# A change to a kernel

A Trainium2 kernel in raw Bass. Each change is traced through the code before it is run; then its result is given, and at the end why.

## The inputs

From the reference program:

~~~python
kernel_name = 'mk_seq_preln_d1_jaxref_r8_da4def'
_drawn_inputs = setup_inputs
def setup_inputs(seed: int=0):
    np.random.seed(seed)
    _w = jnp.asarray
    def _L0_attn_setup():
        import jax, jax.numpy as jnp
        import numpy as np
        DIM = 128
        DIM_HEAD = 64
        HEADS = DIM // DIM_HEAD
        WINDOW = 32
        EPS = 1e-05
        def _rotate_half(x):
            x1, x2 = jnp.split(x, 2, axis=-1)
            return jnp.concatenate((-x2, x1), axis=-1)
        key = jax.random.key(seed)
        k0, k1, k2 = jax.random.split(key, 3)
        B, T = (2, 256)
        x = jax.random.normal(k0, (B, T, DIM), dtype=jnp.float32)
        ln_w = jnp.ones((DIM,), dtype=jnp.float32)
        ln_b = jnp.zeros((DIM,), dtype=jnp.float32)
        w_qkv = jax.random.normal(k1, (3 * DIM, DIM), dtype=jnp.float32) * (1.0 / np.sqrt(DIM))
        w_out = jax.random.normal(k2, (DIM, DIM), dtype=jnp.float32) * (1.0 / np.sqrt(DIM))
        return {'x': x, 'ln_w': ln_w, 'ln_b': ln_b, 'w_qkv': w_qkv, 'w_out': w_out}
    _L0_attn_in = _L0_attn_setup()
    def _L0_ffn_setup():
        import jax, jax.numpy as jnp
        import numpy as np
        E, H, I, K = (8, 128, 256, 2)
        B, S = (4, 256)
        key = jax.random.key(seed)
        k1, k2, k3, k4 = jax.random.split(key, 4)
        x = jax.random.normal(k1, (B, S, H), dtype=jnp.float32)
        router_w = jax.random.uniform(k2, (E, H), dtype=jnp.float32, minval=-1.0, maxval=1.0) / np.sqrt(H).astype(np.float32)
        w13 = jax.random.normal(k3, (E, H, 2 * I), dtype=jnp.float32) * 0.02
        w2 = jax.random.normal(k4, (E, I, H), dtype=jnp.float32) * 0.02
        return {'x': x, 'router_w': router_w, 'w13': w13, 'w2': w2}
    _L0_ffn_in = _L0_ffn_setup()
    _d = {'L0_attn_x': _L0_attn_in['x'], 'L0_attn_ln_w': _L0_attn_in['ln_w'], 'L0_attn_ln_b': _L0_attn_in['ln_b'], 'L0_attn_w_qkv': _L0_attn_in['w_qkv'], 'L0_attn_w_out': _L0_attn_in['w_out'], 'L0_ffn_router_w': _L0_ffn_in['router_w'], 'L0_ffn_w13': _L0_ffn_in['w13'], 'L0_ffn_w2': _L0_ffn_in['w2']}
    _x0 = _d['L0_attn_x']
    _d['L0_attn_x'] = jax.random.normal(jax.random.fold_in(jax.random.key(seed), 1), (4, 1024, 128), dtype=_x0.dtype)
    del _x0
    return _d
def setup_inputs(seed=0):
    import zlib
    import numpy as np
    out = dict(_drawn_inputs(seed))
    spreads = {'L0_attn_ln_w': (1.0, 0.2), 'L0_attn_ln_b': (0.0, 0.1)}
    factors = {'L0_ffn_router_w': 8.0, 'L0_ffn_w13': 8.0, 'L0_ffn_w2': 8.0}
    for name, (base, spread) in spreads.items():
        noise = np.random.default_rng([zlib.crc32(name.encode()), seed]).standard_normal(out[name].shape)
        drawn = base * np.exp(spread * noise) if base else spread * noise
        out[name] = jnp.asarray(drawn.astype(out[name].dtype))
    for name, factor in factors.items():
        out[name] = (out[name] * factor).astype(out[name].dtype)
    return out
~~~

## The kernel

This version passes the check below.

~~~python
import numpy as np
import concourse.bass as bass
from concourse import mybir
from contextlib import ExitStack
BATCH, SEQ, DIM = 4, 1024, 128
HEADS, HEAD, BLOCK = 2, 64, 32
EXPERTS, HIDDEN = 8, 256
P = 128
HALF = 512
TPH = HALF // P
TPB = SEQ // P
HALVES = BATCH * SEQ // HALF
TOKENS = BATCH * SEQ
REGION = TOKENS + P
MOE_TILES = 2 * TOKENS // P + EXPERTS - 1
ROW = DIM + 2
NOWHERE = 4 * TOKENS
WEIGHTS, CONSTS = 8 * 16, 5 * 16
EPS = 1e-5
MASKED = -1e30
def program(nc, x, ln_w, ln_b, w_qk_t, w_rot_t, w_v_in, w_out_t, router_t, w13, w2, cos, sin, ident_in,
            small_in, row_in, squares_in, out):
    F32, F32R, BF16, I32 = mybir.dt.float32, mybir.dt.float32r, mybir.dt.bfloat16, mybir.dt.int32
    ACT, ALU, AX = mybir.ActivationFunctionType, mybir.AluOpType, mybir.AxisListType
    E = EXPERTS
    expert_rows = nc.dram_tensor("expert_rows", [E * REGION + P, ROW], F32).ap()
    results = nc.dram_tensor("results", [2 * TOKENS, DIM], F32).ap()
    ctx = ExitStack()
    with ctx:
        def sb(name, shape, dt=F32):
            return ctx.enter_context(nc.sbuf_tensor(name, shape, dt))
        def sem(name):
            return ctx.enter_context(nc.semaphore(name))
        ident = sb("ident", [P, P])
        squares = sb("squares", [P, 4 * P])
        squares_bf = sb("squares_bf", [P, 4, P], BF16)
        ident_bf = squares_bf[:, 0, :]
        before_bf = squares_bf[:, 1, :]
        ones_bf = squares_bf[:, 2, :]
        mask_bf = squares_bf[:, 3, :].rearrange("p (a c) -> p a c", a=2)
        small = sb("small", [P, 2 * E])
        rows = sb("rows", [1, E * E + MOE_TILES * E + MOE_TILES])
        lnw = sb("lnw", [P, 1])
        lnb = sb("lnb", [P, 1])
        w_qk = sb("w_qk", [P, 2 * DIM])
        w_v = sb("w_v", [P, DIM])
        w_vo = sb("w_vo", [P, HEADS, DIM])
        w_rot = sb("w_rot", [P, 2 * DIM])
        w_o = sb("w_o", [P, DIM])
        w_r = sb("w_r", [P, E])
        w13_split = sb("w13_split", [P, E, 2, 2 * HIDDEN], F32R)
        w2_sb = sb("w2_sb", [P, E, 2, DIM])
        cos_sb = sb("cos_sb", [P, SEQ])
        sin_sb = sb("sin_sb", [P, SEQ])
        pad_rows = sb("pad_rows", [P, ROW])
        minus_half = sb("minus_half", [P, TPB])
        x_t = sb("x_t", [P, TPB, DIM])
        stat1 = sb("stat1", [P, TPB, 6])
        mv1 = sb("mv1", [P, TPB, 2])
        co = sb("co", [P, 9, TPB])
        var12, r12, m_r12, y_bias, var1, r1, m_r1, s_scale, s_bias = (co[:, n, :] for n in range(9))
        y_n = sb("y_n", [P, TPB, DIM])
        s_t = sb("s_t", [P, TPB, DIM])
        xn_t = sb("xn_t", [P, BLOCK + SEQ])
        q_t = sb("q_t", [P, SEQ])
        k_t = sb("k_t", [P, BLOCK + SEQ])
        rope = sb("rope", [P, 4, HALF])
        vo = sb("vo", [P, 2, TPH, HEADS, DIM])
        prob = sb("prob", [P, HEADS * TPH, 64])
        prob_t = sb("prob_t", [P, HEADS * TPH, 2, P])
        smax = sb("smax", [P, HEADS * TPH])
        ssum = sb("ssum", [P, HEADS * TPH])
        srec = sb("srec", [P, HEADS * TPH])
        x2 = sb("x2", [P, 2, TPH, DIM])
        x2_all = sb("x2_all", [P, TOKENS // P, DIM])
        stat2 = sb("stat2", [P, TPH, 6])
        mv2 = sb("mv2", [P, TPH, 2])
        ve2 = sb("ve2", [P, TPH])
        r2 = sb("r2", [P, TPH])
        rowbuf = sb("rowbuf", [P, 2, 2, TPH, ROW])
        x3_t = sb("x3_t", [P, HALF])
        slots = sb("slots", [P, 2, 2, TPH], I32)
        lg = sb("lg", [P, TPH, E])
        ex = sb("ex", [P, TPH, E])
        t8 = [sb(f"t8_{n}", [P, TPH, E]) for n in range(8)]
        t1 = [sb(f"t1_{n}", [P, TPH]) for n in range(10)]
        base = sb("base", [P, E])
        slot_f = sb("slot_f", [P, 2, TPH])
        chosen = sb("chosen", [P, TPH, E], BF16)
        run = sb("run", [P, E])
        tb = [sb(f"tb_{n}", [1, E]) for n in range(5)]
        tb_i = sb("tb_i", [1, 2, E], I32)
        tbe = sb("tbe", [1, E, E])
        tbj = [sb(f"tbj_{n}", [1, MOE_TILES, E]) for n in range(2)]
        tj = [sb(f"tj_{n}", [1, MOE_TILES]) for n in range(3)]
        pad_at = sb("pad_at", [1, E], I32)
        tile_row = sb("tile_row", [1, MOE_TILES], I32)
        tile_exp = sb("tile_exp", [1, MOE_TILES], I32)
        XB = 8
        xg = sb("xg", [P, XB, ROW])
        xg_t = sb("xg_t", [P, 2, 2, P], F32R)
        gate = sb("gate", [P, 2, HIDDEN])
        hid = sb("hid", [P, 2, HIDDEN])
        hid_t = sb("hid_t", [P, 2, 2, P])
        y_sb = sb("y_sb", [P, XB, DIM])
        res = sb("res", [P, BATCH, TPB, 2, DIM])
        w13_sb = res[:].rearrange("p b t k d -> p (b t k d)")[:, 0:E * 2 * HIDDEN].rearrange("p (e n) -> p e n", e=E)
        ps = ctx.enter_context(nc.psum_tensor("ps", [P, 8, 512], F32))
        names = """waited x2_free weights consts w_loaded w_high w_split low_ready x_loaded x_used ln1_var y_coef ln1_coef yn_ready s_ready xT_mm xT_ev q_mm k_mm
            q_read k_read q_ready k_ready values_mm0 values_mm1 values_ev0 values_ev1 sc_mm sc_max sc_sub sc_exp sc_tr
            vo_mm ao_mm x2_ready ln2_var ln2_coef x3_ready x3_copied place_ready x3T_mm x3T_ev lg_mm lg_sub
            lg_exp chosen_ready pos_mm slots_ready x2_stored0 x2_stored1 scattered
            row_2_ready pool_chain pads_known tables padded zeroed halo squares_ready
            g_mm g_silu h_ready hT_mm hT_ev y_mm y_ev
            gT_mm gT_ev
            half_summed summed out_stored  pads_ready""".split()
        S = {n: sem(n) for n in names}
        x2_stored = [S["x2_stored0"], S["x2_stored1"]]
        values_mm = [S["values_mm0"], S["values_mm1"]]
        values_ev = [S["values_ev0"], S["values_ev1"]]
        xg_loaded = [sem(f"xg_loaded{n}") for n in range(XB)]
        y_stored = [sem(f"y_stored{n}") for n in range(XB)]
        res_loaded = [sem(f"res_loaded{b}") for b in range(BATCH)]
        def wait_apart(eng, semaphore, value):
            eng.wait_ge(semaphore, value)
            eng.sem_inc(S["waited"], 1)
        class Chain:
            def __init__(self, eng, name, length):
                self.eng, self.n = eng, length
                self.sems = [sem(f"{name}{k}") for k in range(length)]
            def turn(self, count):
                assert self.n == len(self.sems), (self.n, len(self.sems))
                self.count, self.n = count, 0
            def did(self, ins):
                ins.then_inc(self.sems[self.n], 1)
            def due(self, apart=False):
                (wait_apart if apart else type(self.eng).wait_ge)(self.eng, self.sems[self.n], self.count)
                self.n += 1
            def link(self, ins, apart=False):
                self.did(ins)
                self.due(apart)
        def kept(eng, count):
            return count if isinstance(count, int) else eng.snap(count)
        def read_table(eng, table, start, count, largest):
            _, values = nc.values_load_multi_w_load_instructions(
                table[0:1, bass.ds(start, count)], engines=[eng.engine], min_val=0, max_val=largest,
                skip_runtime_bounds_check_because="the table's entries are clamped when it is made")
            return values
        def run_halves(eng, front, step):
            def two(i, first, last):
                c1, c2 = kept(eng, i + 1), kept(eng, i + 2)
                step(i, 0, None if first else kept(eng, i), c1, c2)
                step(i + 1, 1, c1, c2, None if last else kept(eng, i + 3))
            front(0, 0, 1)
            two(0, True, False)
            with eng.Fori(1, BATCH - 1) as c:
                two(c * 2, False, False)
            two(HALVES - 2, False, True)
        def last_pair(i):
            return isinstance(i, int) and i >= HALVES - 2
        x_h = x.rearrange("b (t p) d -> b p t d", p=P)
        res_h = results.rearrange("(b t p k) d -> b p t k d", t=TPB, p=P, k=2)
        out_h = out.rearrange("b (t p) d -> b p t d", p=P)
        block = ctx.enter_context(nc.Block())
        @block.sync
        def _(sp):
            sp.dma_start(x_t[:], x_h[0]).then_inc(S["x_loaded"], 16)
            for dst, src in ((ident, ident_in), (w_v, w_v_in), (w_o, w_out_t), (lnw, ln_w), (lnb, ln_b),
                             (w_qk, w_qk_t), (w_rot, w_rot_t), (w_r, router_t)):
                sp.dma_start(dst[:], src).then_inc(S["weights"], 16)
            for dst, src in ((cos_sb, cos), (sin_sb, sin), (squares, squares_in), (small, small_in), (rows, row_in)):
                sp.dma_start(dst[:], src).then_inc(S["consts"], 16)
            sp.dma_start(w13_sb, w13.rearrange("e p n -> p e n")).then_inc(S["w_loaded"], 16)
            sp.dma_start(w2_sb[:], w2.rearrange("e (c p) n -> p e c n", p=P)).then_inc(S["w_loaded"], 16)
            def store_x2(i, h, n):
                sp.wait_ge(S["x2_ready"], n)
                sp.dma_start(x2_all[:, bass.ds(i * TPH, TPH), :], x2[:, h]).then_inc(x2_stored[h], 16)
                sp.wait_ge(x2_stored[h], i // 2 * 16 + 16)
                sp.sem_inc(S["x2_free"], 1)
            def step(i, h, n0, n, n1):
                if h == 0 and not last_pair(i):
                    sp.wait_ge(S["x_used"], (i // 2 + 1) * 2)
                    sp.dma_start(x_t[:], x_h[bass.ds(i // 2 + 1, 1)].rearrange("b p t d -> p (b t) d"))\
                        .then_inc(S["x_loaded"], 16)
                store_x2(i, h, n)
            run_halves(sp, lambda i, h, n: None, step)
            sp.wait_ge(S["pads_known"], 1)
            sp.wait_ge(S["pads_ready"], 3)
            for at in read_table(sp, pad_at, 0, E, (E - 1) * REGION + TOKENS):
                sp.dma_start(expert_rows[bass.ds(at, P), :], pad_rows[:]).then_inc(S["padded"], 16)
            sp.dma_start(expert_rows[E * REGION:E * REGION + P, :], pad_rows[:]).then_inc(S["padded"], 16)
            sp.wait_ge(S["tables"], 1)
            first_rows = read_table(sp, tile_row, 0, XB, E * REGION)
            sp.wait_ge(S["scattered"], HALVES * 2 * TPH * 16)
            sp.wait_ge(S["padded"], 16 * (E + 1))
            def load_rows(at, n):
                sp.dma_start(xg[:, n, :], expert_rows[bass.ds(at, P), :]).then_inc(xg_loaded[n], 16)
            for n, at in enumerate(first_rows):
                load_rows(at, n)
            with sp.Fori(1, MOE_TILES // XB) as m:
                for n, at in enumerate(read_table(sp, tile_row, m * XB, XB, E * REGION)):
                    sp.wait_ge(y_stored[n], m * 16)
                    load_rows(at, n)
            full = MOE_TILES // XB
            for n, at in enumerate(read_table(sp, tile_row, full * XB, MOE_TILES - full * XB, E * REGION)):
                sp.wait_ge(y_stored[n], full * 16)
                load_rows(at, n)
            for n in range(XB):
                sp.wait_ge(y_stored[n], 16 * len(range(n, MOE_TILES, XB)))
            for b in range(BATCH):
                sp.dma_start(res[:, b], res_h[b]).then_inc(res_loaded[b], 16)
            for b in range(BATCH):
                for part in range(2):
                    sp.wait_ge(S["summed"], 2 * b + part + 1)
                    t = slice(part * TPH, (part + 1) * TPH)
                    sp.dma_start(out_h[b][:, t, :], x2_all[:, b * TPB + part * TPH:b * TPB + (part + 1) * TPH, :])\
                        .then_inc(S["out_stored"], 16)
            sp.wait_ge(S["out_stored"], 16 * 2 * BATCH)
        @block.gpsimd
        def _(pool):
            pool.memset(minus_half[:], -0.5).then_inc(S["pool_chain"], 1)
            pool.memset(prob_t[:], 0.0).then_inc(S["zeroed"], 1)
            pool.memset(run[:], 0.0).then_inc(S["zeroed"], 1)
            for k in range(2):
                for h in range(2):
                    pool.iota(rowbuf[:, h, k, :, DIM:DIM + 1].bitcast(I32), pattern=[[2 * P, TPH], [0, 1]],
                              base=2 * (h * HALF) + k - 2 * SEQ, channel_multiplier=2).then_inc(S["pool_chain"], 1)
            pool.wait_ge(S["pool_chain"], 5)
            pool.memset(pad_rows[:, 0:DIM], 0.0).then_inc(S["pads_ready"], 1)
            pool.memset(pad_rows[:, DIM + 1:ROW], 0.0).then_inc(S["pads_ready"], 1)
            pool.iota(pad_rows[:, DIM:DIM + 1].bitcast(I32), pattern=[[0, 1]], base=NOWHERE,
                      channel_multiplier=0).then_inc(S["pads_ready"], 1)
            ln1 = Chain(pool, "roots1_link", 7)
            ln2 = Chain(pool, "roots2_link", 1)
            def roots1(n_b):
                ln1.turn(n_b)
                var, mean = mv1[:, :, 1], mv1[:, :, 0]
                wait_apart(pool, S["ln1_var"], n_b)
                ln1.did(pool.tensor_scalar(var12, var, 1.0 + EPS, EPS * EPS, ALU.mult, ALU.add))
                ln1.due(apart=True)
                ln1.link(pool.tensor_tensor(r12, var12, minus_half[:], ALU.pow), apart=True)
                ln1.link(pool.tensor_tensor(m_r12, mean, r12, ALU.mult), apart=True)
                pool.tensor_scalar(y_bias, m_r12, -1.0, None, ALU.mult).then_inc(S["y_coef"], 1)
                ln1.link(pool.tensor_scalar(var1, var, EPS, None, ALU.add), apart=True)
                ln1.link(pool.tensor_tensor(r1, var1, minus_half[:], ALU.pow), apart=True)
                ln1.link(pool.tensor_tensor(m_r1, mean, r1, ALU.mult), apart=True)
                ln1.link(pool.tensor_scalar(s_scale, r1, 1.0, None, ALU.add), apart=True)
                pool.tensor_scalar(s_bias, m_r1, -1.0, None, ALU.mult).then_inc(S["ln1_coef"], 1)
            def rotate_q(h, n):
                wait_apart(pool, S["q_read"], n)
                pool.tensor_tensor(q_t[:, h * HALF:(h + 1) * HALF], rope[:, 0, :], rope[:, 1, :],
                                   ALU.add).then_inc(S["q_ready"], 1)
            def step(i, h, n0, n, n1):
                ln2.turn(n)
                wait_apart(pool, S["ln2_var"], n)
                ln2.link(pool.tensor_scalar(ve2[:], mv2[:, :, 1], EPS, None, ALU.add), apart=True)
                pool.tensor_tensor(r2[:], ve2[:], minus_half[:, 0:TPH], ALU.pow).then_inc(S["ln2_coef"], 1)
                if n1 is not None:
                    rotate_q(1 - h, n1)
                if h == 0 and not last_pair(i):
                    roots1(kept(pool, i // 2 + 2))
                if n0 is not None:
                    dispatch(1 - h, n0)
                place = rowbuf[:, h, :, :, DIM:DIM + 1].bitcast(I32).rearrange("p k t o -> p (k t) o")
                pool.tensor_scalar(place, place, 2.0 * SEQ, None, ALU.add).then_inc(S["place_ready"], 1)
                if n0 is not None:
                    wait_apart(pool, S["scattered"], 2 * TPH * 16 * i)
            def dispatch(h, n):
                wait_apart(pool, S["place_ready"], n)
                wait_apart(pool, S["x3_ready"], n)
                wait_apart(pool, S["x3_copied"], n)
                wait_apart(pool, S["slots_ready"], n)
                for k in range(2):
                    for t in range(TPH):
                        pool.indirect_dma_start(
                            expert_rows[:, :], bass.IndirectOffsetOnAxis(ap=slots[:, h, k, t:t + 1], axis=0),
                            rowbuf[:, h, k, t, :], None).then_inc(S["scattered"], 16)
            roots1(1)
            run_halves(pool, lambda i, h, n: rotate_q(h, n), step)
            dispatch(1, HALVES)
            def store(n):
                pool.indirect_dma_start(
                    results[:, :], bass.IndirectOffsetOnAxis(ap=xg[:, n, DIM:DIM + 1].bitcast(I32), axis=0),
                    y_sb[:, n, :], None, bounds_check=2 * TOKENS - 1, oob_is_err=False).then_inc(y_stored[n], 16)
            with pool.Fori(0, MOE_TILES // XB) as m:
                for n in range(XB):
                    wait_apart(pool, S["y_ev"], m * XB + n + 1)
                    store(n)
            for j in range(MOE_TILES // XB * XB, MOE_TILES):
                pool.wait_ge(S["y_ev"], j + 1)
                store(j % XB)
        @block.tensor
        def _(pe):
            mm, tr = pe.matmul, pe.transpose
            def transpose_x(h, n):
                pe.wait_ge(S["yn_ready"], n)
                for t in range(TPH):
                    last = tr(ps[:, 0, t * P:(t + 1) * P], y_n[:, h * TPH + t, :], ident[:])
                last.then_inc(S["xT_mm"], 1)
            def project(h, c, done):
                xt = xn_t[:, BLOCK + h * HALF:BLOCK + (h + 1) * HALF]
                mm(ps[:, 2 + 2 * c, :], w_qk[:, c * DIM:(c + 1) * DIM], xt, start=True, stop=True)
                mm(ps[:, 3 + 2 * c, :], w_rot[:, c * DIM:(c + 1) * DIM], xt, start=True, stop=True).then_inc(done, 1)
            def project_v(h, s, n):
                pe.wait_ge(S["k_read" if s else "q_read"], n)
                for t in range(TPH):
                    at = (BLOCK if s == 0 else 0) + h * HALF + t * P
                    last = mm(ps[:, 2 + 2 * s + t // 2, t % 2 * 2 * DIM:(t % 2 + 1) * 2 * DIM],
                              xn_t[:, at:at + P], w_vo[:].rearrange("p a d -> p (a d)"), start=True, stop=True)
                last.then_inc(values_mm[s], 1)
            def scores(i, h, n):
                pe.wait_ge(S["q_ready"], n)
                pe.wait_ge(S["k_ready"], n)
                for a in range(HEADS):
                    first = 1 if h == 0 else 0
                    if first:
                        mm(ps[:, a, 0:64], ident_bf, mask_bf[:, 0, :], start=True, stop=True)
                    mm(ps[:, a, 64 * first:64 * TPH], ident_bf,
                       mask_bf[:, 1:2, :].to_broadcast([P, TPH - first, 64]), start=not first, stop=True,
                       skip_group_check=True)
                for t in range(TPH):
                    for g in range(P // BLOCK):
                        at = h * HALF + t * P + g * BLOCK
                        for a in range(HEADS):
                            last = mm(ps[g * BLOCK:(g + 1) * BLOCK, a, t * 64:(t + 1) * 64],
                                      q_t[a * HEAD:(a + 1) * HEAD, at:at + BLOCK],
                                      k_t[a * HEAD:(a + 1) * HEAD, at:at + 2 * BLOCK],
                                      start=False, stop=True, skip_group_check=True)
                last.then_inc(S["sc_mm"], 1)
            def values(i, h, n):
                pe.wait_ge(S["sc_tr"], n)
                for t in range(TPH):
                    for a in range(HEADS):
                        for s in range(2):
                            last = mm(ps[:, 1, t * P:(t + 1) * P], prob_t[:, a * TPH + t, 1 - s, :],
                                      vo[:, s, t, a, :], start=(a == 0 and s == 0), stop=(a == 1 and s == 1))
                last.then_inc(S["ao_mm"], 1)
            def transpose_x3(h, n):
                pe.wait_ge(S["x3_ready"], n)
                for t in range(TPH):
                    last = tr(ps[:, 6, t * P:(t + 1) * P], rowbuf[:, h, 0, t, 0:DIM], ident[:])
                last.then_inc(S["x3T_mm"], 1)
            def logits(n):
                pe.wait_ge(S["x3T_ev"], n)
                for t in range(TPH):
                    last = mm(ps[:, 7, t * E:(t + 1) * E], x3_t[:, t * P:(t + 1) * P], w_r[:], start=True, stop=True)
                last.then_inc(S["lg_mm"], 1)
            def positions(n):
                pe.wait_ge(S["chosen_ready"], n)
                mm(ps[:, 7, 64:64 + TPH * E], before_bf, chosen[:].rearrange("p t e -> p (t e)"),
                   start=True, stop=True, skip_group_check=True)
                for t in range(TPH - 1):
                    later = TPH - 1 - t
                    mm(ps[:, 7, 64 + (t + 1) * E:64 + TPH * E], ones_bf,
                       chosen[:, t:t + 1, :].to_broadcast([P, later, E]), start=False, stop=True,
                       skip_group_check=True)
                for t in range(TPH):
                    last = mm(ps[:, 7, 64 + TPH * E:64 + (TPH + 1) * E], ones_bf, chosen[:, t, :],
                              start=False, stop=True, skip_group_check=True)
                last.then_inc(S["pos_mm"], 1)
            def front(i, h, n):
                transpose_x(h, n)
                pe.wait_ge(S["xT_ev"], n)
                project(h, 0, S["q_mm"])
                project(h, 1, S["k_mm"])
                project_v(h, 0, n)
                pe.wait_ge(S["squares_ready"], 1)
                scores(i, h, n)
                project_v(h, 1, n)
            def step(i, h, n0, n, n1):
                if n1 is not None:
                    transpose_x(1 - h, n1)
                pe.wait_ge(values_ev[1], n)
                values(i, h, n)
                if n1 is not None:
                    pe.wait_ge(S["xT_ev"], n1)
                    project(1 - h, 0, S["q_mm"])
                    project(1 - h, 1, S["k_mm"])
                if n0 is not None:
                    positions(n0)
                if n1 is not None:
                    project_v(1 - h, 0, n1)
                    scores(i + 1, 1 - h, n1)
                transpose_x3(h, n)
                logits(n)
                if n1 is not None:
                    project_v(1 - h, 1, n1)
            pe.wait_ge(S["weights"], WEIGHTS)
            for a in range(HEADS):
                d = slice(a * HEAD, (a + 1) * HEAD)
                last = mm(ps[:, 4 + a, 0:DIM], w_v[d, :], w_o[d, :], start=True, stop=True)
            last.then_inc(S["vo_mm"], 1)
            pe.wait_ge(S["halo"], 3)
            pe.wait_ge(S["zeroed"], 2)
            run_halves(pe, front, step)
            positions(HALVES)
            def rows_t(j, n, p):
                pe.wait_ge(xg_loaded[n], (j // XB + 1) * 16)
                tr(ps[:, 2 + p, 0:P], xg[:, n, 0:DIM], ident[:]).then_inc(S["gT_mm"], 1)
            def hidden(j, p, e):
                pe.wait_ge(S["low_ready"], j + 1)
                mm(ps[:, p, :], xg_t[:, p, 0, :], w13_split[:, bass.ds(e, 1), 1, :], start=True, stop=False)
                mm(ps[:, p, :], xg_t[:, p, 0, :], w13_split[:, bass.ds(e, 1), 0, :], start=False, stop=False)
                mm(ps[:, p, :], xg_t[:, p, 1, :], w13_split[:, bass.ds(e, 1), 0, :], start=False, stop=True)\
                    .then_inc(S["g_mm"], 1)
            def hidden_t(j, p):
                pe.wait_ge(S["h_ready"], j + 1)
                for c in range(2):
                    last = tr(ps[:, 4 + p, c * P:(c + 1) * P], hid[:, p, c * P:(c + 1) * P], ident[:])
                last.then_inc(S["hT_mm"], 1)
            def result(j, p, e):
                pe.wait_ge(S["hT_ev"], j + 1)
                for c in range(2):
                    last = mm(ps[:, 6 + p, 0:DIM], hid_t[:, p, c, :], w2_sb[:, bass.ds(e, 1), c, :],
                              start=(c == 0), stop=(c == 1))
                last.then_inc(S["y_mm"], 1)
            pe.wait_ge(S["w_loaded"], 32)
            pe.wait_ge(S["w_split"], 1)
            pe.wait_ge(S["tables"], 1)
            first = 2 + XB
            e = read_table(pe, tile_exp, 0, first, E - 1)
            rows_t(0, 0, 0)
            rows_t(1, 1, 1)
            hidden(0, 0, e[0])
            rows_t(2, 2, 0)
            hidden(1, 1, e[1])
            hidden_t(0, 0)
            def tile_turn(j, n, p, loaded, e, e_result):
                if loaded is not None:
                    pe.wait_ge(xg_loaded[n], loaded * 16)
                    tr(ps[:, 3 - p, 0:P], xg[:, n, 0:DIM], ident[:]).then_inc(S["gT_mm"], 1)
                hidden(j, p, e)
                hidden_t(j - 1, 1 - p)
                result(j - 2, p, e_result)
            for j in range(2, first):
                tile_turn(j, (j + 1) % XB, j % 2, (j + 1) // XB + 1, e[j], e[j - 2])
            full = (MOE_TILES - first) // XB
            with pe.Fori(0, full) as m:
                e = read_table(pe, tile_exp, m * XB + first - 2, XB + 2, E - 1)
                for n in range(XB):
                    tile_turn(m * XB + first + n, (first + n + 1) % XB, n % 2, m + (first + n + 1) // XB + 1,
                              e[n + 2], e[n])
            rest = first + full * XB
            e = read_table(pe, tile_exp, rest - 2, MOE_TILES - rest + 2, E - 1)
            for j in range(rest, MOE_TILES):
                tile_turn(j, (j + 1) % XB, j % 2, (j + 1) // XB + 1 if j + 1 < MOE_TILES else None,
                          e[j - rest + 2], e[j - rest])
            j = MOE_TILES
            hidden_t(j - 1, (j - 1) % 2)
            result(j - 2, j % 2, e[j - rest])
            result(j - 1, (j - 1) % 2, e[j - rest + 1])
        @block.scalar
        def _(act):
            ac = act.activation
            def normalise(i, h, n):
                act.wait_ge(S["y_coef"], kept(act, i // 2 + 1))
                for t in range(h * TPH, (h + 1) * TPH):
                    last = ac(y_n[:, t, :], x_t[:, t, :], ACT.Identity, bias=y_bias[:, t:t + 1], scale=r12[:, t:t + 1])
                last.then_inc(S["yn_ready"], 1)
                if h == 1:
                    act.wait_ge(S["yn_ready"], n)
                    act.sem_inc(S["x_used"], 1)
            def front_x(i, h, n):
                act.wait_ge(S["xT_mm"], n)
                ac(xn_t[:, BLOCK + h * HALF:BLOCK + (h + 1) * HALF], ps[:, 0, :], ACT.Identity,
                   bias=lnb[:, 0:1], scale=lnw[:, 0:1]).then_inc(S["xT_ev"], 1)
            def take_values(s, n):
                act.wait_ge(values_mm[s], n)
                ac(vo[:, s].rearrange("p t a d -> p (t a d)"), ps[:, 2 + 2 * s:4 + 2 * s, :].rearrange("p b n -> p (b n)"),
                   ACT.Copy).then_inc(values_ev[s], 1)
            def x3_ev(h, n):
                act.wait_ge(S["x3T_mm"], n)
                ac(x3_t[:], ps[:, 6, :], ACT.Copy).then_inc(S["x3T_ev"], 1)
            def copy_x3(h, n):
                act.wait_ge(S["x3_ready"], n)
                ac(rowbuf[:, h, 1, :, 0:DIM], rowbuf[:, h, 0, :, 0:DIM], ACT.Copy).then_inc(S["x3_copied"], 1)
            def residual(i, h):
                act.wait_ge(S["ln1_coef"], kept(act, i // 2 + 1))
                for t in range(h * TPH, (h + 1) * TPH):
                    last = ac(s_t[:, t, :], x_t[:, t, :], ACT.Identity, bias=s_bias[:, t:t + 1],
                              scale=s_scale[:, t:t + 1])
                last.then_inc(S["s_ready"], 1)
                if h == 1:
                    act.wait_ge(S["s_ready"], i + 1)
                    act.sem_inc(S["x_used"], 1)
            def router_exp(n):
                act.wait_ge(S["lg_sub"], n)
                ac(ex[:], lg[:], ACT.Exp).then_inc(S["lg_exp"], 1)
            def front(i, h, n):
                normalise(i, h, n)
                front_x(i, h, n)
                act.wait_ge(S["consts"], CONSTS)
                ac(squares_bf[:].rearrange("p a c -> p (a c)"), squares[:], ACT.Copy).then_inc(S["squares_ready"], 1)
                residual(i, 0)
                residual(i + 1, 1)
                take_values(0, n)
            def step(i, h, n0, n, n1):
                act.wait_ge(S["sc_sub"], n)
                ac(prob[:], prob[:], ACT.Exp, scale=float(HEAD) ** -0.5).then_inc(S["sc_exp"], 1)
                if n0 is not None:
                    router_exp(n0)
                if n1 is not None:
                    normalise(i + 1, 1 - h, n1)
                take_values(1, n)
                if n0 is not None:
                    copy_x3(1 - h, n0)
                if n1 is not None:
                    front_x(i + 1, 1 - h, n1)
                if h == 1 and n1 is not None:
                    residual(i + 1, 0)
                    act.wait_ge(S["x2_ready"], n)
                    residual(i + 2, 1)
                if n1 is not None:
                    take_values(0, n1)
                x3_ev(h, n)
            act.wait_ge(S["weights"], WEIGHTS)
            act.wait_ge(S["vo_mm"], 1)
            ac(w_vo[:], ps[:, 4:6, 0:DIM], ACT.Copy).then_inc(S["halo"], 1)
            run_halves(act, front, step)
            copy_x3(1, HALVES)
            router_exp(HALVES)
            act.wait_ge(S["w_loaded"], 32)
            ac(w13_split[:, :, 0, :], w13_sb, ACT.Copy).then_inc(S["w_high"], 1)
            def silu(j, p):
                act.wait_ge(S["g_mm"], j + 1)
                ac(gate[:, p, :], ps[:, p, 0:HIDDEN], ACT.Silu).then_inc(S["g_silu"], 1)
            def rows_ev(j, p):
                act.wait_ge(S["gT_mm"], j + 1)
                ac(xg_t[:, p, 0, :], ps[:, 2 + p, 0:P], ACT.Copy).then_inc(S["gT_ev"], 1)
            rows_ev(0, 0)
            rows_ev(1, 1)
            silu(0, 0)
            with act.Fori(0, (MOE_TILES - 3) // 2) as m:
                for n in range(2):
                    j = m * 2 + 2 + n
                    rows_ev(j, n)
                    silu(j - 1, 1 - n)
            for j in range(2 + (MOE_TILES - 3) // 2 * 2, MOE_TILES):
                rows_ev(j, j % 2)
                silu(j - 1, (j - 1) % 2)
            silu(MOE_TILES - 1, (MOE_TILES - 1) % 2)
        @block.vector
        def _(dve):
            tt, ts, red = dve.tensor_tensor, dve.tensor_scalar, dve.tensor_reduce
            ln1 = Chain(dve, "stats_link", 1)
            ln2 = Chain(dve, "ln2_link", 1)
            first_pick = Chain(dve, "first_pick_link", 7)
            second_pick = Chain(dve, "second_pick_link", 5)
            weigh = Chain(dve, "weight_link", 6)
            place = Chain(dve, "place_link", 6)
            sc = Chain(dve, "score_link", 4)
            def stats(n_b):
                ln1.turn(n_b)
                dve.wait_ge(S["x_loaded"], n_b * 16)
                for t in range(TPB):
                    last = dve.bn_stats(stat1[:, t, :], x_t[:, t, :])
                ln1.link(last, apart=True)
                for t in range(TPB):
                    last = dve.bn_aggr(mv1[:, t, :], stat1[:, t, :])
                last.then_inc(S["ln1_var"], 1)
            def rotate_parts(h, n, c, made, read):
                at = slice(h * HALF, (h + 1) * HALF)
                dve.wait_ge(made, n)
                tt(rope[:, 2 * c, :], ps[:, 2 + 2 * c, :], cos_sb[:, at], ALU.mult)
                tt(rope[:, 2 * c + 1, :], ps[:, 3 + 2 * c, :], sin_sb[:, at], ALU.mult).then_inc(read, 1)
            def rotate_k(h, n):
                dve.wait_ge(S["k_read"], n)
                tt(k_t[:, BLOCK + h * HALF:BLOCK + (h + 1) * HALF], rope[:, 2, :], rope[:, 3, :],
                   ALU.add).then_inc(S["k_ready"], 1)
            def softmax_a(i, h, n):
                sc.turn(n)
                s = ps[:, 0:2, 0:TPH * 64].rearrange("p a (t k) -> p a t k", k=64)
                dve.wait_ge(S["sc_mm"], n)
                sc.link(red(smax[:], s, AX.X, ALU.max))
                tt(prob[:].rearrange("p (a t) k -> p a t k", a=HEADS), s,
                   smax[:].rearrange("p (a t) -> p a t", a=HEADS).unsqueeze(3).to_broadcast([P, HEADS, TPH, 64]),
                   ALU.subtract).then_inc(S["sc_sub"], 1)
            def softmax_b(n0, n):
                dve.wait_ge(S["sc_exp"], n)
                sc.did(red(ssum[:], prob[:], AX.X, ALU.add))
                if n0 is not None:
                    route_start(n0)
                sc.due()
                sc.link(dve.reciprocal(srec[:], ssum[:]))
                sc.link(tt(prob[:], prob[:], srec[:].unsqueeze(2).to_broadcast([P, HEADS * TPH, 64]), ALU.mult),
                        apart=True)
                for g in range(P // BLOCK):
                    q = slice(g * BLOCK, (g + 1) * BLOCK)
                    last = dve.transpose(prob_t[q, :, :, q].rearrange("p n s q -> p (n s) q"),
                                         prob[q].rearrange("p n (s k) -> p (n s) k", k=BLOCK))
                last.then_inc(S["sc_tr"], 1)
            def sum_x2(i, h, n):
                dve.wait_ge(S["s_ready"], n)
                dve.wait_ge(S["ao_mm"], n)
                dve.wait_ge(S["x2_free"], n)
                tt(x2[:, h].rearrange("p t d -> p (t d)"), ps[:, 1, :],
                   s_t[:, h * TPH:(h + 1) * TPH, :].rearrange("p t d -> p (t d)"), ALU.add)\
                    .then_inc(S["x2_ready"], 1)
                dve.wait_ge(S["x2_ready"], n)
                for t in range(TPH):
                    last = dve.bn_stats(stat2[:, t, :], x2[:, h, t, :])
                ln2.turn(n)
                ln2.link(last, apart=True)
                for t in range(TPH):
                    last = dve.bn_aggr(mv2[:, t, :], stat2[:, t, :])
                last.then_inc(S["ln2_var"], 1)
            def second_norm(i, h, n):
                dve.wait_ge(S["ln2_coef"], n)
                for t in range(TPH):
                    last = ts(rowbuf[:, h, 0, t, 0:DIM], x2[:, h, t, :], mv2[:, t, 0:1], r2[:, t:t + 1],
                              ALU.subtract, ALU.mult)
                last.then_inc(S["x3_ready"], 1)
            per_e = lambda a: a.unsqueeze(2).to_broadcast([P, TPH, E])
            rank = small[:, 0:E].unsqueeze(1).to_broadcast([P, TPH, E])
            top_p, second_p = t1[1], t1[3]
            first, second, masked = t8[2], t8[5], t8[6]
            total, total_eps, kept_sum, kept_rec = t1[5:9]
            row_of, row_1, row_2 = t8[0], t8[1], t8[3]
            def route_start(n):
                first_pick.turn(n)
                logit = ps[:, 7, 0:TPH * E].rearrange("p (t e) -> p t e", e=E)
                dve.wait_ge(S["lg_mm"], n)
                first_pick.link(red(t1[0][:], logit, AX.X, ALU.max))
                tt(lg[:], logit, per_e(t1[0][:]), ALU.subtract).then_inc(S["lg_sub"], 1)
            def route_first(n):
                same, key, top = t8[0], t8[1], t1[2]
                weigh.turn(n)
                dve.wait_ge(S["lg_exp"], n)
                first_pick.did(red(top_p[:], ex[:], AX.X, ALU.max))
                weigh.did(red(total[:], ex[:], AX.X, ALU.add))
                first_pick.due()
                first_pick.did(tt(same[:], ex[:], per_e(top_p[:]), ALU.is_equal))
                weigh.due()
                weigh.did(dve.scalar_tensor_tensor(out=total_eps[:], in0=total[:], scalar=1e-6, in1=top_p[:],
                                                   op0=ALU.mult, op1=ALU.add))
                first_pick.due()
                first_pick.link(tt(key[:], same[:], rank, ALU.mult))
                first_pick.link(red(top[:], key[:], AX.X, ALU.max))
                first_pick.link(tt(first[:], key[:], per_e(top[:]), ALU.is_equal))
                first_pick.link(dve.scalar_tensor_tensor(out=masked[:], in0=first[:], scalar=-4.0, in1=ex[:],
                                                         op0=ALU.mult, op1=ALU.add))
            def route_second(h, n):
                same, key, top = t8[3], t8[4], t1[4]
                second_pick.turn(n)
                second_pick.link(red(second_p[:], masked[:], AX.X, ALU.max))
                second_pick.did(tt(same[:], masked[:], per_e(second_p[:]), ALU.is_equal))
                weigh.due()
                weigh.did(tt(kept_sum[:], total_eps[:], second_p[:], ALU.add))
                second_pick.due()
                second_pick.did(tt(key[:], same[:], rank, ALU.mult))
                weigh.due()
                weigh.did(dve.reciprocal(kept_rec[:], kept_sum[:]))
                second_pick.due()
                second_pick.did(red(top[:], key[:], AX.X, ALU.max))
                weigh.due()
                weigh.did(tt(rowbuf[:, h, 0, :, DIM + 1], top_p[:], kept_rec[:], ALU.mult))
                second_pick.due()
                second_pick.did(tt(second[:], key[:], per_e(top[:]), ALU.is_equal))
                weigh.due()
                weigh.did(tt(rowbuf[:, h, 1, :, DIM + 1], second_p[:], kept_rec[:], ALU.mult))
                second_pick.due()
                tt(chosen[:], first[:], second[:], ALU.add).then_inc(S["chosen_ready"], 1)
                weigh.due()
            counts = ps[:, 7, 64:64 + (TPH + 1) * E].rearrange("p (t e) -> p t e", e=E)
            def places_1(n):
                place.turn(n)
                place.did(tt(base[:], run[:], small[:, E:2 * E], ALU.add))
            def places_2(n):
                dve.wait_ge(S["pos_mm"], n)
                place.due()
                place.did(tt(row_of[:], counts[:, 0:TPH, :], base[:].unsqueeze(1).to_broadcast([P, TPH, E]), ALU.add))
            def places_3(n):
                place.due()
                place.did(tt(row_1[:], row_of[:], first[:], ALU.mult))
                tt(row_2[:], row_of[:], second[:], ALU.mult).then_inc(S["row_2_ready"], 1)
            def places_4(n):
                place.due()
                place.did(red(slot_f[:, 0, :], row_1[:], AX.X, ALU.add))
                dve.wait_ge(S["row_2_ready"], n)
                place.due()
                place.did(red(slot_f[:, 1, :], row_2[:], AX.X, ALU.add))
            def places_5(h, n):
                place.due()
                place.did(tt(run[:], counts[:, TPH, :], run[:], ALU.add))
                dve.tensor_copy(slots[:, h], slot_f[:]).then_inc(S["slots_ready"], 1)
                place.due()
            def step(i, h, n0, n, n1):
                softmax_a(i, h, n)
                softmax_b(n0, n)
                if n0 is not None:
                    route_first(n0)
                    route_second(1 - h, n0)
                if h == 0 and not last_pair(i):
                    stats(kept(dve, i // 2 + 2))
                sum_x2(i, h, n)
                if n1 is not None:
                    rotate_parts(1 - h, n1, 0, S["q_mm"], S["q_read"])
                    rotate_parts(1 - h, n1, 1, S["k_mm"], S["k_read"])
                    rotate_k(1 - h, n1)
                if n0 is not None:
                    places_1(n0)
                    places_2(n0)
                    places_3(n0)
                    places_4(n0)
                    places_5(1 - h, n0)
                second_norm(i, h, n)
            def front(i, h, n):
                dve.wait_ge(S["consts"], CONSTS)
                rotate_parts(h, n, 0, S["q_mm"], S["q_read"])
                rotate_parts(h, n, 1, S["k_mm"], S["k_read"])
                rotate_k(h, n)
            dve.sem_inc(S["x2_free"], 2)
            dve.memset(xn_t[:, 0:BLOCK], 0.0).then_inc(S["halo"], 1)
            dve.memset(k_t[:, 0:BLOCK], 0.0).then_inc(S["halo"], 1)
            stats(1)
            dve.wait_ge(S["zeroed"], 2)
            run_halves(dve, front, step)
            route_start(HALVES)
            route_first(HALVES)
            route_second(1, HALVES)
            places_1(HALVES)
            places_2(HALVES)
            places_3(HALVES)
            places_4(HALVES)
            places_5(1, HALVES)
            ct = Chain(dve, "table_link", 12)
            ct.turn(1)
            lk = ct.link
            le = rows[0:1, 0:E * E].rearrange("o (e f) -> o e f", f=E)
            jj = rows[0:1, E * E:E * E + MOE_TILES * E].rearrange("o (j e) -> o j e", e=E)
            j128 = rows[0:1, E * E + MOE_TILES * E:]
            lk(tt(tb[0][:], run[0:1, :], small[0:1, E:2 * E], ALU.add))
            dve.tensor_copy(pad_at[:], tb[0][:]).then_inc(S["pads_known"], 1)
            lk(ts(tb_i[:, 0, :], run[0:1, :], float(P - 1), None, ALU.add))
            lk(ts(tb_i[:, 1, :], tb_i[:, 0, :], 7, None, ALU.arith_shift_right))
            lk(dve.tensor_copy(tb[1][:], tb_i[:, 1, :]))
            lk(tt(tbe[:], le, tb[1][:].unsqueeze(1).to_broadcast([1, E, E]), ALU.mult))
            lk(red(tb[2][:], tbe[:], AX.X, ALU.add))
            lk(ts(tb[3][:], tb[1][:], -float(P), float(REGION), ALU.mult, ALU.add))
            lk(tt(tbj[0][:], tb[2][:].unsqueeze(1).to_broadcast([1, MOE_TILES, E]), jj, ALU.is_le))
            lk(tt(tbj[1][:], tbj[0][:], tb[3][:].unsqueeze(1).to_broadcast([1, MOE_TILES, E]), ALU.mult))
            lk(red(tj[0][:], tbj[1][:], AX.X, ALU.add))
            lk(tt(tj[1][:], tj[0][:], j128, ALU.add))
            dve.tensor_scalar(tile_row[:], tj[1][:], float(E * REGION), None, ALU.min)
            lk(red(tj[2][:], tbj[0][:], AX.X, ALU.add))
            dve.tensor_scalar(tile_exp[:], tj[2][:], float(E - 1), None, ALU.min).then_inc(S["tables"], 1)
            dve.wait_ge(S["w_high"], 1)
            tt(w13_split[:, :, 1, :], w13_sb, w13_split[:, :, 0, :].bitcast(F32), ALU.subtract)\
                .then_inc(S["w_split"], 1)
            def rows_low(j, p):
                dve.wait_ge(S["gT_ev"], j + 1)
                tt(xg_t[:, p, 1, :], ps[:, 2 + p, 0:P], xg_t[:, p, 0, :].bitcast(F32), ALU.subtract)\
                    .then_inc(S["low_ready"], 1)
            def gated(j, p):
                dve.wait_ge(S["g_silu"], j + 1)
                tt(hid[:, p, :], ps[:, p, HIDDEN:2 * HIDDEN], gate[:, p, :], ALU.mult).then_inc(S["h_ready"], 1)
            def hidden_ev(j, p):
                dve.wait_ge(S["hT_mm"], j + 1)
                dve.tensor_copy(hid_t[:, p].rearrange("p c q -> p (c q)"), ps[:, 4 + p, 0:2 * P])\
                    .then_inc(S["hT_ev"], 1)
            def result_ev(j, p, n, turn):
                dve.wait_ge(S["y_mm"], j + 1)
                if not isinstance(j, int) or j >= XB:
                    dve.wait_ge(y_stored[n], turn * 16)
                ts(y_sb[:, n, :], ps[:, 6 + p, 0:DIM], xg[:, n, DIM + 1:ROW], None, ALU.mult).then_inc(S["y_ev"], 1)
            def turn(j):
                if j + 1 < MOE_TILES:
                    rows_low(j + 1, (j + 1) % 2)
                if j >= 1:
                    hidden_ev(j - 1, (j - 1) % 2)
                gated(j, j % 2)
                if j >= 2:
                    result_ev(j - 2, j % 2, (j - 2) % XB, (j - 2) // XB)
            first = 2 + XB
            rows_low(0, 0)
            for j in range(first):
                turn(j)
            full = (MOE_TILES - first) // XB
            with dve.Fori(0, full) as m:
                for n in range(XB):
                    j = m * XB + first + n
                    rows_low(j + 1, 1 - n % 2)
                    hidden_ev(j - 1, 1 - n % 2)
                    gated(j, n % 2)
                    result_ev(j - 2, n % 2, n, m + 1)
            for j in range(first + full * XB, MOE_TILES):
                turn(j)
            j = MOE_TILES
            hidden_ev(j - 1, (j - 1) % 2)
            result_ev(j - 2, j % 2, (j - 2) % XB, (j - 2) // XB)
            result_ev(j - 1, (j - 1) % 2, (j - 1) % XB, (j - 1) // XB)
            dve.wait_ge(x2_stored[0], 16 * (HALVES // 2))
            dve.wait_ge(x2_stored[1], 16 * (HALVES // 2))
            for b in range(BATCH):
                dve.wait_ge(res_loaded[b], 16)
                for part in range(2):
                    tile = x2_all[:, b * TPB + part * TPH:b * TPB + (part + 1) * TPH, :]
                    t = slice(part * TPH, (part + 1) * TPH)
                    tt(tile, tile, res[:, b, t, 0, :], ALU.add).then_inc(S["half_summed"], 1)
                    dve.wait_ge(S["half_summed"], 2 * b + part + 1)
                    tt(tile, tile, res[:, b, t, 1, :], ALU.add).then_inc(S["summed"], 1)
def _tables():
    inv = (1.0 / np.float32(10000.0) ** (np.arange(0, HEAD, 2, dtype=np.float32) / np.float32(HEAD))).astype(np.float32)
    angle = (np.arange(SEQ, dtype=np.float32)[None, :] * inv[:, None]).astype(np.float32)
    cos = np.tile(np.cos(angle), (4, 1)).astype(np.float32)
    sin = np.sin(angle).astype(np.float32)
    sin = np.tile(np.concatenate([-sin, sin]), (2, 1)).astype(np.float32)
    k, m = np.arange(P)[:, None], np.arange(P)[None, :]
    q, key = np.arange(P)[:, None], np.arange(64)[None, :] - BLOCK
    dist = q % BLOCK - key
    seen = (dist >= 0) & (dist < BLOCK)
    start = seen & ((q >= BLOCK) | (key >= 0))
    mask = np.concatenate([np.where(s, 0.0, MASKED) for s in (start, seen)], axis=1)
    squares = np.concatenate([k == m, k < m, np.ones((P, P)), mask], axis=1).astype(np.float32)
    e = np.arange(EXPERTS)
    small = np.tile(np.concatenate([EXPERTS - e, e * REGION]).astype(np.float32), (P, 1))
    j = np.arange(MOE_TILES)
    row = np.concatenate([(e[None, :] <= e[:, None]).ravel(), np.repeat(j, EXPERTS), j * P]).astype(np.float32)
    return {"cos": cos, "sin": sin, "ident": (k == m).astype(np.float32), "small": small,
            "row": row[None, :], "squares": squares}
def kernel(L0_attn_x, L0_attn_ln_w, L0_attn_ln_b, L0_attn_w_qkv, L0_attn_w_out, L0_ffn_router_w,
           L0_ffn_w13, L0_ffn_w2):
    import concourse.bacc as bacc
    from concourse.bass_utils import run_bass_kernel_spmd
    qkv_t = np.asarray(L0_attn_w_qkv).T
    swap = np.arange(2 * DIM).reshape(-1, 2, HEAD // 2)[:, ::-1].ravel()
    arrays = {
        "x": L0_attn_x, "ln_w": np.asarray(L0_attn_ln_w)[:, None], "ln_b": np.asarray(L0_attn_ln_b)[:, None],
        "w_qk_t": qkv_t[:, :2 * DIM], "w_rot_t": qkv_t[:, swap], "w_v": np.asarray(L0_attn_w_qkv)[2 * DIM:],
        "w_out_t": np.asarray(L0_attn_w_out).T,
        "router_t": np.asarray(L0_ffn_router_w).T, "w13": L0_ffn_w13, "w2": L0_ffn_w2, **_tables(),
    }
    arrays = {n: np.ascontiguousarray(a) for n, a in arrays.items()}
    nc = bacc.Bacc("TRN2", target_bir_lowering=False, num_devices=1)
    args = [nc.dram_tensor(f"in_{n}", a.shape, mybir.dt.from_np(a.dtype), kind="ExternalInput").ap()
            for n, a in arrays.items()]
    args.append(nc.dram_tensor("out", (BATCH, SEQ, DIM), mybir.dt.float32, kind="ExternalOutput").ap())
    program(nc, *args)
    r = run_bass_kernel_spmd(nc, [{f"in_{n}": a for n, a in arrays.items()}], core_ids=[0])
    return r.results[0]["out"]
~~~

## The check

Each version is built for the chip and then run in the instruction-level simulator with its race detector on. The run must end, and the outputs must be finite and agree with the reference within bounds. A version can fail by a data race, a semaphore race, a deadlock, NaN or inf, wrong values, a read of memory that it has not written, or a refusal by the build. The simulator fills memory that was never written with NaN and refuses most reads of bytes that still belong to an earlier tile. The race detector takes semaphore waits and drains, with what follows from them, as order. Queue order serves between TensorE's matmuls and transposes, except in the row-tile case below; on another engine it does not order a compute instruction's write after an earlier compute instruction's read, whatever the distance. It also counts as data races, when nothing orders them, two engines on one PSUM bank and 32-partition quadrant, reads included; two matmuls from different row tiles of one tiling mode into one bank and quadrant; and two Pool instructions in which different Q7 cores both read or both write the same 16 partitions, the cores being counted from each operand's start partition. A wait on an engine's compute instruction covers its earlier compute instructions. Most reads of SBUF or PSUM bytes last written under another tensor's name are refused, padding included.

## Change 1, to the kernel above

~~~diff
--- before.py
+++ after.py
@@ -96,7 +96,7 @@
         pad_at = sb("pad_at", [1, E], I32)
         tile_row = sb("tile_row", [1, MOE_TILES], I32)
         tile_exp = sb("tile_exp", [1, MOE_TILES], I32)
-        XB = 8
+        XB = 12
         xg = sb("xg", [P, XB, ROW])
         xg_t = sb("xg_t", [P, 2, 2, P], F32R)
         gate = sb("gate", [P, 2, HIDDEN])
~~~

### Trace

1. The single hunk sets `XB` from 8 to 12. It reshapes `xg` to [P, 12, 130] and `y_sb` to [P, 12, 128], and makes 12 semaphores each of `xg_loaded` and `y_stored`. It also changes the table read lengths, slot numbers and loop splits on SP, Pool, PE and DVE. PSUM banks and the ScalarE loops do not use `XB`.

2. Space. `xg` grows by 4·520 = 2080 bytes and `y_sb` by 4·512 = 2048. Adding the buffers per partition: through `sin_sb` 59748; through `k_t` 85676; through `prob_t` 112300; through `x2_all` 132876; through `rowbuf` 141356; through `tile_exp` 151544; `xg` 6240, `xg_t`, `gate`, `hid` and `hid_t` 8192, `y_sb` 6144, `res` 32768. The total is 204888. The Trainium skill's SBUF page gives about 208 KiB usable. That leaves about 8,000 bytes, more than small alignment gaps over ninety tensors would take.

3. Semaphores. The name string holds 72, the chains 50, `res_loaded` 4, and the two slot lists now 24, so 150 in all. The NeuronCore has 256, and the growth is 8.

4. SP loads. `MOE_TILES` is 64 + 7 = 71, and 71 // 12 = 5. The first reads cover rows 0..11. `sp.Fori(1, MOE_TILES // XB)` runs m = 1..4, tiles 12..59: at m = 1 slot 0 waits `y_stored[0]` ≥ 16, at m = 4 ≥ 64. The tail reads `tile_row` from 60, length 11, ending at 70, with waits of 80. The last waits are 16·6 for slots 0..10 and 16·5 for slot 11. Pool stores slot 11 for tiles 11, 23, 35, 47, 59, which is five times, so the wait can be met.

5. Pool stores. `Fori(0, 5)` covers tiles 0..59 with `y_ev` ≥ m·12 + n + 1. The tail runs `range(60, 71)` with slots 0..10 through `store(j % XB)`. All 71 tiles are stored once.

6. PE turns. `first` = 14, so the prologue plus `range(2, 14)` handles hidden tiles 0..13, reading 14 expert entries. At j = 11 the next tile 12 uses slot 0 and count 12 // 12 + 1 = 2, value 32, matching SP's second load of slot 0. `full` = 57 // 12 = 4. At m = 0, n = 0, j is 14, the next slot is 15 % 12 = 3 and the count 2: tile 15 is the second load of slot 3. At m = 3, n = 11, j = 61, next tile 62 gives 26 % 12 = 2 and count 3 + 2 + 1 = 6, equal to 62 // 12 + 1. The table read at m = 3 spans 48..61. `rest` = 62; the tail reads 60..70, and its final indices 9 and 10 name tiles 69 and 70.

7. Does the parity passed as `n % 2` survive? j = 12m + 14 + n has the parity of n since 12 and 14 are even. The PE banks and the `xg_t` halves therefore agree with ScalarE's `j % 2`.

8. DVE. Unrolled turns reach j = 13, whose `result_ev` is for tile 11 in slot 11; `j >= XB` is false there, and slot 11 has no earlier store. In the Fori, tile 12m + 12 + n has slot n and wait (m + 1)·16: tile 12 waits 16, tile 59 waits 64. The tail starts at j = 62, tile 60, slot 0, turn 5, wait 80. Tile 70 is slot 10, turn 5. All match the store counts.

9. Could a deeper ring lock up? DVE for tile 12 needs the store of tile 0, which needs only `y_ev` ≥ 1. SP for tile 12 needs the same. Each wait points to an older tile.

10. Slot reuse order. A reload of `xg[n]` follows `y_stored[n]`. That store followed `y_ev`, which closes DVE's read of the scale column, and DVE had waited `y_mm`, later than PE's transpose of that slot. One DMA is in flight per slot semaphore, so full counts of 16 are unambiguous, as the Trainium skill's DMA page requires.

11. Registers. PE now keeps 14 expert values against 10 before, and SP 12 against 8. The Trainium skill does not give a register count, so this remains a small open build risk. The bank 6/7 reuse is still covered by `h_ready`, which follows the older `result_ev` in DVE's work.

12. Weighing: every count, slot and parity works at 12, and space holds. The riskiest new access is the reload of slot 0 for tile 12, closed by `sp.wait_ge(y_stored[n], m * 16)`. The forecast is a pass, with register pressure in the build as the remaining doubt.

Verdict before the run: it passes the check (chance of passing: 90 in 100).

### Result

The version passed the check.

## Why change 1 passed

A near version failed with a data race:

~~~text
PsumBankConflict: PSUM bank conflict (core 0): PE WRITE(ps) and the earlier DVE READ(ps) both use PSUM bank 3, partitions 0-31, and nothing orders them: the earlier instruction is DVE instruction #577 and engine PE is only synchronized with DVE instructions through #575.
Prior Instruction I-3924 : DVE TensorTensor wait:S[gT_ev]>=16 out=[dt.float32r@xg_t_set+384:[[512, 128], [1, 128]]] in=[dt.float32@ps_set+1536:[[4096, 128], [1, 128]], dt.float32@xg_t_set+256:[[512, 128], [1, 128]]] op=AluOpType.subtract  update:S[low_ready]++1
[cut]
~~~

From that version to this one:

~~~diff
--- before.py
+++ after.py
@@ -97,5 +97,5 @@
         tile_row = sb("tile_row", [1, MOE_TILES], I32)
         tile_exp = sb("tile_exp", [1, MOE_TILES], I32)
-        XB = 13
+        XB = 12
         xg = sb("xg", [P, XB, ROW])
         xg_t = sb("xg_t", [P, 2, 2, P], F32R)
~~~

The easiest break is the loop bodies' hard-coded parity. PE's `tile_turn(m * XB + first + n, ..., n % 2, ...)` and DVE's `rows_low(j + 1, 1 - n % 2)` take the buffer half from `n`. The unrolled turns and ScalarE use the true tile parity. With `XB = 12`, `first` is 14 and j = 12m + 14 + n, so `n % 2` equals j's parity on every trip.

With `XB = 13`, `first` is 15. DVE's last unrolled turn, j = 14, runs `rows_low(15, 1)`: wait `gT_ev` ≥ 16 and a read of bank 3, the instruction in the message. PE's first loop turn, j = 15, passes p = 0, so the transpose of tile 16 goes to `ps[:, 3 - p, 0:P]`, bank 3 instead of 2. It is PE's first write to bank 3 after the transpose of tile 15, so it is the PE write in the message. Of `low_ready`, PE has waited only for 15, in turn 14; its furthest wait on DVE is `h_ready` ≥ 14 in `hidden_t(13, ...)`, two DVE instructions before `rows_low(15, 1)`, as #575 is before #577. The wait for `low_ready` ≥ 16 comes later, in `hidden(15, ...)`.

With right parity, turn j overwrites the bank of tile j − 1, whose DVE read `pe.wait_ge(S["low_ready"], j + 1)` covered in the previous turn. The deciding rule, one PSUM bank and quadrant between two engines needs order, is in the message and in the Trainium skill's PSUM page, which makes the near version's collision a hardware error.

The trace in hindsight. The forecast was right. Step 7 decided it: it asks whether the parity passed as `n % 2` survives and closes it because 12 and 14 are even, which is exactly what the near version breaks. The recounts agree: 204888 bytes used with about 8,000 left, 150 semaphores, loop trips, slots, table ranges and wait values. Step 12 named the reload of slot 0 as the riskiest access; that is closed too, but the near version fails at bank 3, one of the two transpose banks, whose `low_ready` guard the trace did not spell out. Step 11 left the register count open as a guess; the build accepting 14 expert values on PE and 12 row values on SP settles it.

To carry over. When a ring depth also sets a loop's unroll and its first index, check that a two-way buffer index taken from the inner counter (`n % 2`) still equals the tile's real parity, at the seam between unrolled turns and loop as well as from trip to trip.
